# A change to a kernel

A Trainium2 kernel in raw Bass for eight cores. Each change is traced through the code before it is run; then its result is given, and at the end why.

## The inputs

From the reference program:

~~~python
kernel_name = 'mk_sandwich_d1_jaxref_1024_9f6f2f'
~~~

The reference program's inputs, by name, type and shape, before any split over the cores:

~~~text
L0_attn_x: float32 [8, 2048, 1024]
L0_attn_ln1_w: float32 [1024]
L0_attn_ln1_b: float32 [1024]
L0_attn_Wqk: float32 [256, 1024]
L0_attn_bqk: float32 [256]
L0_attn_Wv: float32 [2048, 1024]
L0_attn_bv: float32 [2048]
L0_attn_Wg: float32 [2048, 1024]
L0_attn_bg: float32 [2048]
L0_attn_Wo: float32 [1024, 2048]
L0_attn_bo: float32 [1024]
L0_attn_ln2_w: float32 [1024]
L0_attn_ln2_b: float32 [1024]
L0_attn_gamma: float32 [4, 256]
L0_attn_beta: float32 [4, 256]
L0_attn_pos_emb: float32 [65]
L0_ffn_W_fc: float32 [4096, 1024]
L0_ffn_b_fc: float32 [4096]
L0_ffn_A_fc: float32 [16, 1024]
L0_ffn_B_fc: float32 [4096, 16]
L0_ffn_W_proj: float32 [1024, 4096]
L0_ffn_b_proj: float32 [1024]
L0_ffn_A_proj: float32 [16, 4096]
L0_ffn_B_proj: float32 [1024, 16]
~~~

## The kernel

This version passes the check below. Parts that the changes do not touch are left out, as marked.

~~~python
import math
import numpy as np
import concourse.bass as bass
import concourse.mybir as mybir
from concourse.bass_utils import run_bass_kernel_spmd
F32 = mybir.dt.float32
BF16 = mybir.dt.bfloat16
I32 = mybir.dt.int32
AX = mybir.AxisListType.X
AF = mybir.ActivationFunctionType
OP = mybir.AluOpType
NCORES = 8
T = 2048
D = 1024
DQK = 256
E = 2048
FF = 4096
G = 64
NT = T // 128
ND = D // 128
NF = FF // 128
EPS = 1e-5
PI = math.pi
INV2PI = 1.0 / (2.0 * PI)
PI_LO = float(np.nextafter(np.float32(np.pi), np.float32(0.0)))
LORA_SCALING = 2.0
MAGIC = float(1.5 * 2 ** 23)
RSQRT_BITS = float(0x5f3759df)
PORD = list(range(16, 20)) + list(range(24, 32)) + list(range(16)) + \
    list(range(20, 24))
HEAD_ORDER = (3, 0, 2, 1)
def proj_after(o1):
    return o1 >= 4 and o1 % 3 != 0
NP1 = sum(proj_after(o) for o in range(NF))
class Count:
    def __init__(self):
        self.n = 0
    def up(self):
        self.n += 1
        return 1
def build_nc():
    nc = bass.Bass("TRN2", target_bir_lowering=False)
    dr = lambda name, shape, dt, kind: nc.dram_tensor(name, shape, dt, kind=kind).ap()
    x_h = dr("x", [T, D], F32, "ExternalInput")
    wqk_h = dr("wqk", [128, 8 * DQK], F32, "ExternalInput")
    wv_h = dr("wv", [4, 128, 8 * 512], F32, "ExternalInput")
# ... lines 47 to 61 left out
    scr_q = nc.dram_tensor("scr_q", [2, 128], F32, kind="Internal").ap()
    x2_scr = nc.dram_tensor("scr_x2", [T, D], BF16, kind="Internal").ap()
    KB = 1024
    RU = 16512
    RW = RU + 64 * KB
    RY = RW + 64 * KB
    RX = RY + 32 * KB
    RS = RX + 16 * KB
    RC = RS + 16 * KB
    def at(name, cols, dt, offset):
        return nc.alloc_sbuf_tensor_at(name, [128, cols], dt, offset=offset)
    U = at("U", 32768, BF16, RU)
    H = at("H", 32768, BF16, RU)
    TAB = at("TAB", 32768, BF16, RU)
    ZX = at("ZX", 32768, BF16, RU)
    ANG = at("ANG", 16384, F32, RU)
    TABv = TAB[:, :].rearrange("p (k s c) -> p k s c", k=4, s=16)
    ANGv = ANG[:, :].rearrange("p (k s c) -> p k s c", k=4, s=8)
    TURN = ANGv[:, :, 2, :]
    RND = ANGv[:, :, 3, :]
    M1 = TABv[:, 0:2, 15, :]
    M2 = TABv[:, 2:4, 15, :]
    def u_at(k, ei):
        return U[:, (k * 16 + ei) * 512:(k * 16 + ei + 1) * 512]
    def zx_at(t):
        i = t % 8
        o = ((i // 2) * 16 + 11 + 2 * (i % 2)) * 512
        return ZX[:, o:o + 1024]
    V = at("V", 8192, BF16, RW)
    WA = at("WA", 4096, BF16, RW + 16 * KB)
    WC = at("WC", 4096, BF16, RW + 24 * KB)
    LKT = at("LKT", 4096, BF16, RW + 32 * KB)
    WB = at("WB", 4096, BF16, RW + 40 * KB)
    LQ = at("LQ", 4096, BF16, RW + 48 * KB)
    ATT = at("ATT", 2048, BF16, RW + 56 * KB)
    LINKV = at("LINKV", 1024, BF16, RW + 60 * KB)
    WQK = at("WQK", 2048, BF16, RW + 60 * KB)
    XB = at("XB", 3 * 1024, BF16, RW)
    ZT = at("ZT", 2 * 1024, BF16, RW + 6 * KB)
    OL = at("OL", 1024, BF16, RW + 10 * KB)
    Z2 = at("Z2", 2 * 1024, BF16, RW + 12 * KB)
    WF = WB
    WPJ = at("WPJ", 32 * 1024, BF16, RW)
    WPX = at("WPX", 4 * 1024, BF16, RX)
    WOX = at("WOX", 8 * 1024, BF16, RX)
    def wpj_at(f):
        if 20 <= f < 24:
            return WPX[:, (f - 20) * 1024:(f - 19) * 1024]
        return WPJ[:, f * 1024:(f + 1) * 1024]
    def wo_at(ei):
        if ei < 8:
            return WOX[:, ei * 1024:(ei + 1) * 1024]
        w = WC if ei < 12 else WA
        return w[:, (ei % 4) * 1024:(ei % 4 + 1) * 1024]
    Y = at("Y", 16384, BF16, RY)
    OUT = at("OUT", 2 * 1024, F32, RY)
    X2T = at("X2T", 2 * 1024, BF16, RY + 8 * KB)
    def y_at(h, c, lo, n):
        o = (h * 8 + c) * 1024 + lo
        return Y[:, o:o + n]
    QK = at("QK", 2 * 1024, BF16, RX)
    UB = at("UB", 2 * 1024, BF16, RX + 4 * KB)
    LKF = at("LKF", 1024, BF16, RX + 8 * KB)
    QQ = at("QQ", 1024, BF16, RX + 10 * KB)
    QKK = at("QKK", 1024, BF16, RX + 12 * KB)
    SQ = at("SQ", 256, F32, RX + 14 * KB)
    BPJ = at("BPJ", 1024, BF16, RX + 8 * KB)
    APJ = at("APJ", 1024, BF16, RX + 10 * KB)
    BPJF = at("BPJF", 1024, F32, RX + 12 * KB)
    STG = at("STG", 4 * 1024, F32, RS)
    def stg_at(n):
        return STG[:, (n % 4) * 1024:(n % 4 + 1) * 1024]
    pos = [RC]
    def const(name, cols, dt):
        size = cols * (4 if dt == F32 else 2)
        t = at(name, cols, dt, pos[0])
        pos[0] += (size + 31) // 32 * 32
        return t
# ... lines 140 to 142 left out
    BRW = const("BRW", 1024, BF16)
    BFCT = const("BFCT", 2048, BF16)
    AFC = const("AFC", 256, BF16)
    IDON = const("IDON", 256, BF16)
    IDENT = IDON[:, 0:128]
    ONES = IDON[:, 128:256]
    COLS = const("COLS", 146, F32)
    LN1W = COLS[:, 0:8]
    LN1B = COLS[:, 8:16]
    GAMT = COLS[:, 16:24]
    BETT = COLS[:, 24:32]
    BQK = COLS[:, 32:34]
    BGC = COLS[:, 34:50]
    BFCC = COLS[:, 50:82]
    BIAS64 = COLS[:, 82:146]
    PIDX = const("PIDX", 1, F32)
    FREQ = const("FREQ", 1, F32)
    HPI = const("HPI", 1, F32)
    EPSC = const("EPSC", 1, F32)
    NHALF = const("NHALF", 4, F32)
    E16 = const("E16", 1, F32)
    NE16 = const("NE16", 1, F32)
    PSC = const("PSC", 1, F32)
    ST6 = const("ST6", 4 * 12, F32)
    MV = const("MV", 2 * 8, F32)
    VR = const("VR", 2 * 4, F32)
    RV = const("RV", 2 * 4, F32)
    LA = const("LA", 2 * 4, F32)
    LB = const("LB", 2 * 4, F32)
    NM = const("NM", 2 * 4, F32)
    RY0 = const("RY0", 2 * 4, F32)
    RT = const("RT", 2 * 4, F32)
    RYI = RY0.bitcast(I32)
    VRI = VR.bitcast(I32)
    MXP = const("MXP", 64, F32)
    MXC = const("MXC", 2, F32)
    QS = const("QS", 8, F32)
    QS2 = const("QS2", 8, F32)
    FSC = at("FSC", 2 * 128, F32, RC + 4 * KB)
    T2P = at("T2P", 1024, BF16, RC)
    PP = [nc.alloc_psum_tensor("PP%d" % i, [128, 1024], F32) for i in range(4)]
    def bank(b):
        return PP[b // 2][:, (b % 2) * 512:(b % 2 + 1) * 512]
    sm = nc.alloc_semaphore
# ... lines 187 to 192 left out
    stg_s = [sm("staged%d" % i) for i in range(4)]
    wqk_s = sm("ld_wqk")
    wv_s = [sm("ld_wv%d" % i) for i in range(4)]
# ... lines 196 to 200 left out
    x2l_s = [sm("x2_tile0"), sm("x2_tile1")]
    ot_s = [sm("out_stored0"), sm("out_stored1")]
    idx_s = sm("iotas")
    pv = sm("pool_step")
    rs_s = sm("rsqrt_done")
    ms_s = sm("memsets")
    yTmm_s = sm("yT_mm")
    qkmm_s = sm("qk_mm")
    vmm_s = sm("v_mm")
    gmm_s = sm("gate_mm")
# ... lines 211 to 223 left out
    yev_s = sm("yT_out")
    tab_s = sm("sincos")
    qkev_s = sm("qk_out")
    vev_s = sm("v_out")
    gev_s = sm("gate_out")
# ... lines 229 to 237 left out
    bpj_s = sm("bpj_scaled")
    ofin_s = sm("ffn_ln_out")
    dv = sm("dve_step")
    tabr_s = sm("angles")
    guess_s = sm("rsqrt_guess")
    lnv_s = sm("ln_var")
    lnb_s = sm("ln_coefs")
    zdone_s = sm("z_tile")
    rope_s = sm("rope_done")
    lkev_s = sm("lkT_out")
    att_s = sm("att_done")
# ... lines 249 to 256 left out
    with nc.Block() as block:
        @block.sync
        def _(sp):
            for n in range(NT):
                if n >= 4:
                    sp.wait_ge(zdone_s, n - 3)
                sp.dma_start(out=stg_at(n), in_=x_h[n * 128:(n + 1) * 128, :]
                             ).then_inc(stg_s[n % 4], 16)
            for i in range(64):
                if i < 4:
                    sp.wait_ge(zdone_s, 13 + i)
                else:
                    sp.wait_ge(mx_s, i - 3)
                src = wfc_h[i] if i < 32 else wpj_h[i - 32]
                sp.dma_start(out=stg_at(i), in_=src
                             ).then_inc(stg_s[i % 4], 16)
            def spread_max(r):
                sp.wait_ge(mxs_s, r + 1)
                sp.dma_start(out=scr_q[r:r + 1, :].rearrange("o p -> p o"),
                             in_=MXC[:, r:r + 1]).then_inc(qsc_s[r], 16)
                sp.wait_ge(qsc_s[r], 16)
                sp.dma_start(out=FSC[:, r * 128:(r + 1) * 128],
                             in_=scr_q[r:r + 1, :].broadcast_to([128, 128])
                             ).then_inc(qsc_s[r], 16)
            spread_max(0)
            for o1 in range(4):
                sp.wait_ge(mx_s, 61 + o1)
                sp.dma_start(out=stg_at(o1), in_=wfc_h[o1]
                             ).then_inc(stg_s[o1 % 4], 16)
            spread_max(1)
            order = [("f", o1) for o1 in range(4)]
            for o1 in range(4, NF):
                order.append(("f", o1))
                if proj_after(o1):
                    order.append(("p", sum(proj_after(o) for o in range(o1))))
            order += [("p", i) for i in range(NP1, NF)]
            order += [("f", NF + o1) for o1 in range(NF)]
            for n in range(4, len(order)):
                kind, i = order[n - 4]
                sp.wait_ge(q1_s if kind == "f" else q2_s, i + 1)
                kind, i = order[n]
                src = wfc_h[i % NF] if kind == "f" else wpj_h[PORD[i]]
                sp.dma_start(out=stg_at(n), in_=src
                             ).then_inc(stg_s[n % 4], 16)
        @block.gpsimd
        def _(g):
            k_pv = Count()
            def rsqrt(k):
                o = (k % 2) * 4
                y = RY0[:, o:o + 4]
                r = RT[:, o:o + 4]
                g.wait_ge(guess_s, k + 1)
                if k == 0:
                    g.wait_ge(ms_s, 4)
                g.tensor_tensor(out=RV[:, o:o + 4], in0=VR[:, o:o + 4], in1=NHALF[:, :], op=OP.pow).then_inc(rs_s, 1)
            g.iota(PIDX[:, :], [[1, 1]], channel_multiplier=1,
                   allow_small_or_imprecise_dtypes=True).then_inc(idx_s, 1)
            g.dma_start(out=WQK[:, :], in_=wqk_h).then_inc(wqk_s, 16)
            g.memset(HPI[:, :], PI_LO / 2).then_inc(ms_s, 1)
            g.memset(EPSC[:, :], EPS).then_inc(ms_s, 1)
            for r in range(4):
                g.dma_start(out=BRW[32 * r:32 * r + 1, :],
                            in_=bv_h[r // 2:r // 2 + 1, :]
                            ).then_inc(brw_s, 16)
            g.iota(RND, [[512, 4], [1, 512]], channel_multiplier=0,
                   allow_small_or_imprecise_dtypes=True).then_inc(idx_s, 1)
            g.memset(ATT[:, :], 0.0).then_inc(ms_s, 1)
            g.memset(NHALF[:, :], -0.5).then_inc(ms_s, 1)
            g.wait_ge(stg_s[2], 16)
            g.dma_start(out=WA[:, :], in_=wv_h[0]).then_inc(wv_s[0], 16)
            rsqrt(0)
            g.wait_ge(stg_s[2], 32)
            g.dma_start(out=WB[:, :], in_=wg_h[0]).then_inc(wg_s[0], 16)
            rsqrt(1)
            rsqrt(2)
            g.dma_start(out=WC[:, :], in_=wg_h[1]).then_inc(wg_s[1], 16)
            rsqrt(3)
            g.dma_start(out=LN2W[:, :], in_=ln2w_h).then_inc(ln2_s, 16)
            g.dma_start(out=LN2B[:, :], in_=ln2b_h).then_inc(ln2_s, 16)
            g.dma_start(out=AFC[:, :], in_=afc_h).then_inc(lor_s, 16)
            g.dma_start(out=BFCT[:, :], in_=bfct_h).then_inc(lor_s, 16)
            g.wait_ge(vmm_s, 16)
            g.dma_start(out=WA[:, :], in_=wv_h[1]).then_inc(wv_s[1], 16)
            g.wait_ge(gmm_s, 16)
            g.dma_start(out=WB[:, :], in_=wg_h[2]).then_inc(wg_s[2], 16)
            g.wait_ge(att_s, 4)
            g.dma_start(out=WOX[:, 0:4096], in_=wo_h[0]).then_inc(wo_s, 16)
            g.dma_start(out=WOX[:, 4096:8192], in_=wo_h[1]).then_inc(wo_s, 16)
            g.wait_ge(gmm_s, 32)
            g.dma_start(out=WC[:, :], in_=wv_h[2]).then_inc(wv_s[2], 16)
            g.wait_ge(vmm_s, 32)
            g.dma_start(out=WA[:, :], in_=wg_h[3]).then_inc(wg_s[3], 16)
# ... lines 349 to 391 left out
        def _(pe):
            def lk_transpose(r):
                pe.wait_ge(rope_s, 4 * r + 1)
                for c2 in range(2):
                    if r < 3:
                        pe.wait_ge(yev_s, 8 * r + 15 + c2)
                    elif c2 == 0:
                        pe.wait_ge(att_s, r)
                    else:
                        pe.wait_ge(lkev_s, 2 * r)
                    for tt in range(4):
                        m = pe.matmul(bank(6 + c2)[:, tt * 128:(tt + 1) * 128],
                                      LKF[:, c2 * 512 + tt * 128:
                                          c2 * 512 + (tt + 1) * 128],
                                      IDENT, start=True, stop=True)
                    m.then_inc(lktmm_s, 1)
            def scores(r):
                pe.wait_ge(rope_s, 4 * r + 3)
                pe.wait_ge(lkev_s, 2 * r + 1)
                for p in range(4):
                    for c2 in range(2):
                        m = pe.matmul(bank(6)[:, p * 128:(p + 1) * 128],
                                      QKK[:, c2 * 512 + p * 128:
                                          c2 * 512 + (p + 1) * 128],
                                      QQ[:, c2 * 512 + p * 128:
                                         c2 * 512 + (p + 1) * 128],
                                      start=c2 == 0, stop=c2 == 1)
                m.then_inc(scmm_s, 1)
            def v_chunk(gr, k):
                w = (WA, WA, WC, WB)[gr]
                if k == 0:
                    pe.wait_ge(wv_s[gr], 16)
                row = 64 * (gr // 2)
                col = (gr % 2) * 512
                for pr in range(2):
                    for q in range(2):
                        tt = 2 * pr + q
                        nv = 16 * gr + 4 * k + tt
                        if nv >= 4:
                            pe.wait_ge(vev_s, nv - 3)
                        if gr and k == 0 and tt < 2:
                            pe.wait_ge(lkvev_s, 2 * (gr - 1) + tt + 1)
                        rw = row + 32 * q
                        pe.matmul(bank(tt), ONES[rw:rw + 1, :],
                                  BRW[rw:rw + 1, col:col + 512],
                                  start=True, stop=False)
                    for q in range(2):
                        tt = 2 * pr + q
                        for c in range(ND):
                            m = pe.matmul(
                                bank(tt),
                                y_at(k // 2, c, (k % 2) * 512 + tt * 128, 128),
                                w[:, c * 512:(c + 1) * 512],
                                start=False, stop=c == ND - 1)
                        m.then_inc(vmm_s, 1)
            def gate_item(gr, k, e):
                w = (WB, WC, WB, WA)[gr]
                if k == 0 and e == 0:
                    pe.wait_ge(wg_s[gr], 16)
                ng = 16 * gr + 4 * k + e
                if gr == 0 and e < 2:
                    pe.wait_ge(qkev_s, 2 * k + e + 1)
                else:
                    pe.wait_ge(gev_s, ng - 1)
                for c in range(ND):
                    m = pe.matmul(
                        bank(4 + ng % 2),
                        w[:, c * 512 + e * 128:c * 512 + (e + 1) * 128],
                        y_at(k // 2, c, (k % 2) * 512, 512),
                        start=c == 0, stop=c == ND - 1)
                m.then_inc(gmm_s, 1)
            def gate_chunk(gr, k):
                for e in range(4):
                    gate_item(gr, k, e)
# ... lines 466 to 499 left out
                                      ATT[:, t * 128:(t + 1) * 128],
                                      start=False, stop=p == 3)
                    m.then_inc(pamm_s, 1)
            def y_transpose(k, c):
                if c >= 2:
                    pe.wait_ge(yev_s, 8 * k + c - 1)
                elif c == 0:
                    pe.wait_ge(zdone_s, 4 * k + 4)
                    if k >= 2:
                        pe.wait_ge(att_s, k - 1)
                elif k >= 2:
                    pe.wait_ge(lkev_s, 2 * k - 2)
                if k == 1 and c < 2:
                    pe.wait_ge(yev_s, 7 + c)
                for tt in range(4):
                    m = pe.matmul(
                        bank(6 + c % 2)[:, tt * 128:(tt + 1) * 128],
                        zx_at(4 * k + tt)[:, c * 128:(c + 1) * 128],
                        IDENT, start=True, stop=True)
                m.then_inc(yTmm_s, 1)
            def qk_chunk(k):
                pe.wait_ge(yev_s, 8 * k + 8)
                if k == 0:
                    pe.wait_ge(wqk_s, 16)
                for qc in range(2):
                    if k:
                        pe.wait_ge(gev_s, 4 * (k - 1) + 3 + qc)
                    for c in range(ND):
                        m = pe.matmul(bank(4 + qc),
                                      WQK[:, c * 256 + qc * 128:
                                          c * 256 + (qc + 1) * 128],
                                      y_at(k // 2, c, (k % 2) * 512, 512),
                                      start=c == 0, stop=c == ND - 1)
                    m.then_inc(qkmm_s, 1)
            pe.wait_ge(ld_s, 32)
            pe.wait_ge(ms_s, 3)
            for c in range(ND):
                y_transpose(0, c)
            for k in range(4):
                if k:
                    lk_transpose(k - 1)
# ... lines 541 to 543 left out
                else:
                    pe.wait_ge(brw_s, 64)
                v_chunk(0, k)
                for e in range(4):
                    gate_item(0, k, e)
                    if k < 3:
                        for c in (((), (0, 1), (2, 3, 4), (5, 6, 7))[e]):
                            y_transpose(k + 1, c)
            lk_transpose(3)
            gate_chunk(1, 0)
            scores(3)
            gate_chunk(1, 1)
            gate_chunk(1, 2)
            gate_chunk(1, 3)
            for gr in range(4):
# ... lines 559 to 720 left out
        def _(a):
# ... lines 722 to 730 left out
            def head(r, j):
                hidx = HEAD_ORDER[j]
                n = 4 * r + j
                if n >= 2:
                    a.wait_ge(rope_s, n - 1)
                if j == 0:
                    a.wait_ge(qkev_s, 2 * r + 2)
                for c2 in range(2):
                    q = (r % 2) * 1024 + c2 * 512
                    o = (n % 2) * 1024 + c2 * 512
                    a.activation(out=UB[:, o:o + 512], in_=QK[:, q:q + 512],
                                 func=ident,
                                 bias=BETT[:, 4 * c2 + hidx:4 * c2 + hidx + 1],
                                 scale=GAMT[:, 4 * c2 + hidx:
                                            4 * c2 + hidx + 1]
                                 ).then_inc(ub_s, 1)
            def v_out(gr, k):
                for tt in range(4):
                    n = 16 * gr + 4 * k + tt
                    a.wait_ge(vmm_s, n + 1)
                    t = 4 * k + tt
                    a.activation(out=V[:, t * 512:(t + 1) * 512],
                                 in_=bank(tt), func=AF.Silu
                                 ).then_inc(vev_s, 1)
            def gate_out(gr, k, e0, e1):
                for e in range(e0, e1):
                    n = 16 * gr + 4 * k + e
                    a.wait_ge(gmm_s, n + 1)
                    ei = 4 * gr + e
                    a.activation(out=u_at(k, ei), in_=bank(4 + n % 2),
                                 func=AF.Silu, bias=BGC[:, ei:ei + 1]
                                 ).then_inc(gev_s, 1)
            def y_out(k, c):
                a.wait_ge(yTmm_s, 8 * k + c + 1)
                a.activation(out=y_at(k // 2, c, (k % 2) * 512, 512),
                             in_=bank(6 + c % 2), func=ident,
                             bias=LN1B[:, c:c + 1], scale=LN1W[:, c:c + 1]
                             ).then_inc(yev_s, 1)
            def qk_out(k):
                for qc in range(2):
                    a.wait_ge(qkmm_s, 2 * k + qc + 1)
                    q = (k % 2) * 1024 + qc * 512
                    a.activation(out=QK[:, q:q + 512], in_=bank(4 + qc),
                                 func=AF.Silu, bias=BQK[:, qc:qc + 1]
                                 ).then_inc(qkev_s, 1)
            for c in range(ND):
                y_out(0, c)
            a.wait_ge(tabr_s, 1)
            a.wait_ge(ms_s, 2)
            a.activation(out=TABv[:, :, 9, :], in_=TURN, func=AF.Sin,
                         scale=2 * PI_LO).then_inc(tab_s, 1)
            a.wait_ge(tabr_s, 2)
            for sl in (8, 10):
                a.activation(out=TABv[:, :, sl, :], in_=RND, func=AF.Sin,
                             bias=HPI[:, :], scale=-2 * PI_LO
                             ).then_inc(tab_s, 1)
            for k in range(4):
                qk_out(k)
                head(k, 0)
                head(k, 1)
                v_out(0, k)
                if k < 3:
                    gate_out(0, k, 0, 2)
                    y_out(k + 1, 0)
                    head(k, 2)
                    y_out(k + 1, 1)
                    gate_out(0, k, 2, 3)
                    for c in (2, 3, 4):
                        y_out(k + 1, c)
                    gate_out(0, k, 3, 4)
                    for c in (5, 6, 7):
                        y_out(k + 1, c)
                    head(k, 3)
                else:
                    gate_out(0, k, 0, 4)
                    head(k, 2)
                    gate_out(1, 0, 0, 2)
                    head(k, 3)
                    gate_out(1, 0, 2, 4)
            gate_out(1, 1, 0, 4)
            gate_out(1, 2, 0, 4)
            gate_out(1, 3, 0, 4)
            for gr in range(4):
# ... lines 814 to 874 left out
            def lora1_out(h):
                a.wait_ge(t1mm_s, h + 1)
                a.activation(out=T1[:, :], in_=PP[3][:, :], func=ident,
                             scale=QS[:, 5:6]).then_inc(t1ev_s, 1)
# ... lines 879 to 931 left out
        def _(v):
# ... lines 933 to 935 left out
            def stats(lo, hi, st, mv):
                v.bn_stats(out=ST6[:, st * 12:st * 12 + 6], in_=lo
                           ).then_inc(dv, k_dv.up())
                v.bn_stats(out=ST6[:, st * 12 + 6:st * 12 + 12], in_=hi
                           ).then_inc(dv, k_dv.up())
                v.wait_ge(dv, k_dv.n)
                v.bn_aggr(out=mv, in_=ST6[:, st * 12:st * 12 + 12]
                          ).then_inc(dv, k_dv.up())
            def stage_wait():
                n = staged[0]
                staged[0] += 1
                v.wait_ge(stg_s[n % 4], 16 * (n // 4 + 1))
                return stg_at(n)
            def x_stats(k):
                par = k % 2
                mv3 = MV[:, par * 8:par * 8 + 8].rearrange(
                    "p (t s) -> p t s", s=2)
                for tt in range(4):
                    x = stage_wait()
                    stats(x[:, 0:512], x[:, 512:1024], tt, mv3[:, tt, :])
                o = par * 4
                v.wait_ge(dv, k_dv.n)
                v.tensor_scalar(out=VR[:, o:o + 4], in0=mv3[:, :, 1],
                                scalar1=1.0 + EPS, scalar2=EPS * EPS,
                                op0=OP.mult, op1=OP.add
                                ).then_inc(dv, k_dv.up())
                v.wait_ge(dv, k_dv.n)
                v.tensor_scalar(out=RYI[:, o:o + 4], in0=VRI[:, o:o + 4],
                                scalar1=-0.5, scalar2=RSQRT_BITS, op0=OP.mult,
                                op1=OP.add).then_inc(guess_s, 1)
            def x_norm(k):
                par = k % 2
                o = par * 4
                v.wait_ge(rs_s, k + 1)
                if k >= 2:
                    v.wait_ge(yTmm_s, 8 * (k - 1))
                for tt in range(4):
                    m = MV[:, par * 8 + 2 * tt:par * 8 + 2 * tt + 1]
                    v.tensor_scalar(out=zx_at(4 * k + tt),
                                    in0=stg_at(4 * k + tt), scalar1=m,
                                    scalar2=RV[:, o + tt:o + tt + 1],
                                    op0=OP.subtract, op1=OP.mult
                                    ).then_inc(zdone_s, 1)
            def tables():
                v.wait_ge(idx_s, 2)
                v.wait_ge(freq_s, 1)
                v.tensor_scalar(out=TURN, in0=RND, scalar1=FREQ[:, 0:1],
                                scalar2=INV2PI, op0=OP.mult, op1=OP.mult
                                ).then_inc(dv, k_dv.up())
                v.wait_ge(dv, k_dv.n)
                v.tensor_scalar(out=RND, in0=TURN, scalar1=MAGIC,
                                scalar2=MAGIC, op0=OP.add, op1=OP.subtract
                                ).then_inc(dv, k_dv.up())
                v.wait_ge(dv, k_dv.n)
                v.tensor_tensor(out=TURN, in0=TURN, in1=RND, op=OP.subtract
                                ).then_inc(tabr_s, 1)
                v.wait_ge(tabr_s, 1)
                v.scalar_tensor_tensor(out=RND, in0=TURN, scalar=0.25,
                                       in1=TURN, op0=OP.is_ge,
                                       op1=OP.subtract).then_inc(tabr_s, 1)
            def rope(r, j, d0, d1):
                n = 4 * r + j
                ub = UB[:, (n % 2) * 1024:(n % 2 + 1) * 1024].rearrange(
                    "p (c k) -> p c k", c=2)
                v.wait_ge(ub_s, 2 * n + 2)
                v.wait_ge(rope_s, n)
                v.tensor_mul(out=M1, in0=ub, in1=TABv[:, r, 8:10, :]
                             ).then_inc(dv, k_dv.up())
                v.tensor_mul(out=M2, in0=ub, in1=TABv[:, r, 9:11, :]
                             ).then_inc(dv, k_dv.up())
                v.wait_ge(dv, k_dv.n)
                v.tensor_sub(out=d0, in0=M1[:, 0, :], in1=M1[:, 1, :]
                             ).then_inc(dv, k_dv.up())
                v.tensor_add(out=d1, in0=M2[:, 0, :], in1=M2[:, 1, :]
                             ).then_inc(rope_s, 1)
# ... lines 1011 to 1013 left out
            def rotate(r, j):
                if r == 0 and j == 0:
                    v.wait_ge(tab_s, 3)
                if j == 0:
                    if r:
                        v.wait_ge(lktmm_s, 2 * r)
                    rope(r, 0, LKF[:, 0:512], LKF[:, 512:1024])
                elif j == 1:
                    if r:
                        v.wait_ge(scmm_s, r)
                    rope(r, 1, QQ[:, 0:512], QQ[:, 512:1024])
                elif j == 2:
                    rope(r, 2, QKK[:, 0:512], QKK[:, 512:1024])
                else:
                    rope(r, 3, LQ[:, r * 512:(r + 1) * 512],
                         LQ[:, T + r * 512:T + (r + 1) * 512])
            def lk_out(r):
                for c2 in range(2):
                    v.wait_ge(lktmm_s, 2 * r + c2 + 1)
                    v.tensor_copy(
                        out=LKT3[:, 4 * r:4 * r + 4, c2 * 128:(c2 + 1) * 128],
                        in_=bank(6 + c2).rearrange("p (t k) -> p t k", t=4)
                    ).then_inc(lkev_s, 1)
            def attention(r):
                v.wait_ge(scmm_s, r + 1)
                at3 = ATT[:, r * 512:(r + 1) * 512].rearrange(
                    "p (c k) -> p c k", c=4)
                for hf in range(2):
                    q = slice(64 * hf, 64 * hf + 64)
                    b3 = COLS[q, 82:146].unsqueeze(1).broadcast_to([64, 4, 64])
                    v.scalar_tensor_tensor(
                        out=sq3[q, :, :], in0=pc3[q, :, 64 * hf:64 * hf + 64],
                        scalar=1.0 / G, in1=b3, op0=OP.mult, op1=OP.add
                    ).then_inc(dv, k_dv.up())
                v.wait_ge(dv, k_dv.n)
                v.scalar_tensor_tensor(
                    out=at3[0:64, :, 0:64], in0=sq3[0:64, :, :], scalar=0.0,
                    in1=sq3[0:64, :, :], op0=OP.max, op1=OP.mult
                ).then_inc(dv, k_dv.up())
                v.scalar_tensor_tensor(
                    out=at3[64:128, :, 64:128], in0=sq3[64:128, :, :],
                    scalar=0.0, in1=sq3[64:128, :, :], op0=OP.max,
                    op1=OP.mult).then_inc(att_s, 1)
# ... lines 1057 to 1071 left out
            def gated(gr, k):
                for e in range(4):
                    n = 16 * gr + 4 * k + e
                    u = u_at(k, 4 * gr + e)
                    v.wait_ge(pamm_s, n + 1)
                    v.wait_ge(gev_s, n + 1)
                    v.tensor_tensor(out=u, in0=bank(6 + n % 2), in1=u,
                                    op=OP.mult).then_inc(gt_s, 1)
            def scales(r, qsl):
                v.wait_ge(qsc_s[r], 32)
                v.tensor_reduce(out=qsl[:, 0:1],
                                in_=FSC[:, r * 128:(r + 1) * 128], axis=AX,
                                op=OP.max).then_inc(dv, k_dv.up())
                v.wait_ge(dv, k_dv.n)
                v.reciprocal(out=qsl[:, 1:2], in_=qsl[:, 0:1]
                             ).then_inc(dv, k_dv.up())
                v.tensor_single_scalar(out=qsl[:, 3:4], in_=qsl[:, 0:1],
                                       scalar=1.0 / 127.0, op=OP.mult
                                       ).then_inc(dv, k_dv.up())
                v.wait_ge(dv, k_dv.n)
                v.tensor_single_scalar(out=qsl[:, 2:3], in_=qsl[:, 1:2],
                                       scalar=127.0, op=OP.mult
                                       ).then_inc(dv, k_dv.up())
                v.tensor_tensor(out=qsl[:, 4:5], in0=qsl[:, 3:4],
                                in1=qsl[:, 3:4], op=OP.mult
                                ).then_inc(dv, k_dv.up())
                v.wait_ge(dv, k_dv.n)
                v.tensor_single_scalar(out=qsl[:, 5:6], in_=qsl[:, 2:3],
                                       scalar=LORA_SCALING, op=OP.mult
                                       ).then_inc(qs_s, 1)
                v.wait_ge(qs_s, r + 1)
# ... lines 1103 to 1110 left out
            def quant_fc(n):
                if n >= 4:
                    v.wait_ge(fmm_s, n - 3)
                quantise(QS, WF[:, (n % 4) * 1024:(n % 4 + 1) * 1024], q1_s)
# ... lines 1115 to 1187 left out
            def final_add(t):
                ou = OUT[:, (t % 2) * 1024:(t % 2 + 1) * 1024]
                v.wait_ge(ofin_s, t + 1)
                v.wait_ge(x2l_s[t % 2], 16 * (t // 2 + 1))
                v.tensor_add(out=ou, in0=ou,
                             in1=X2T[:, (t % 2) * 1024:(t % 2 + 1) * 1024]
                             ).then_inc(out_s, 1)
            x_stats(0)
            x_norm(0)
            v.wait_ge(ld_s, 32)
            v.wait_ge(ms_s, 3)
            tables()
            v.tensor_single_scalar(out=E16[:, :], in_=PIDX[:, :], scalar=16.0,
                                   op=OP.is_equal).then_inc(dv, k_dv.up())
            v.wait_ge(dv, k_dv.n)
            v.tensor_scalar(out=NE16[:, :], in0=E16[:, :], scalar1=-1.0,
                            scalar2=1.0, op0=OP.mult, op1=OP.add
                            ).then_inc(dv, k_dv.up())
            for k in range(4):
                if k:
                    lk_out(k - 1)
                if k < 3:
                    x_stats(k + 1)
                if k:
                    attention(k - 1)
                rotate(k, 0)
                if k < 3:
                    x_norm(k + 1)
                for j in range(1, 4):
                    rotate(k, j)
            lk_out(3)
            attention(3)
# ... lines 1220 to 1267 left out
    def by_group(w):
        wt = np.asarray(w).T.reshape(8, 128, 4, 512)
        return ct(wt.transpose(2, 1, 0, 3).reshape(4, 128, 4096))
# ... lines 1271 to 1325 left out
~~~

## The check

Each version is built for the chip and then run in the instruction-level simulator with its race detector on. The run must end, and the outputs must be finite and agree with the reference within bounds. A version can fail by a data race, a semaphore race, a deadlock, NaN or inf, wrong values, a read of memory that it has not written, or a refusal by the build. The simulator fills memory that was never written with NaN and refuses most reads of bytes that still belong to an earlier tile.

## Change 1, to the kernel above

~~~diff
--- before.py
+++ after.py
@@ -5,7 +5,6 @@
 from concourse.bass_utils import run_bass_kernel_spmd
 F32 = mybir.dt.float32
 BF16 = mybir.dt.bfloat16
-I32 = mybir.dt.int32
 AX = mybir.AxisListType.X
 AF = mybir.ActivationFunctionType
 OP = mybir.AluOpType
@@ -25,13 +24,25 @@
 PI_LO = float(np.nextafter(np.float32(np.pi), np.float32(0.0)))
 LORA_SCALING = 2.0
 MAGIC = float(1.5 * 2 ** 23)
-RSQRT_BITS = float(0x5f3759df)
 PORD = list(range(16, 20)) + list(range(24, 32)) + list(range(16)) + \
     list(range(20, 24))
 HEAD_ORDER = (3, 0, 2, 1)
 def proj_after(o1):
     return o1 >= 4 and o1 % 3 != 0
 NP1 = sum(proj_after(o) for o in range(NF))
+GATE_ORDER = [(g, k, e)
+              for g, k in ((0, 0), (0, 1), (1, 0), (0, 2), (1, 1), (0, 3),
+                           (1, 2), (1, 3), (2, 0), (2, 1), (2, 2), (2, 3),
+                           (3, 0), (3, 1), (3, 2), (3, 3))
+              for e in range(4)]
+GATE_AT = {it: n for n, it in enumerate(GATE_ORDER)}
+def gates_beside(k):
+    if k == 0:
+        return []
+    return [(0, k - 1, e) for e in range(4)] + \
+        ([(1, k - 2, e) for e in range(4)] if k > 1 else [])
+def y_count(k, c):
+    return c // 2 + 1 if k == 0 else 8 * k - 4 + c + 1
 class Count:
     def __init__(self):
         self.n = 0
@@ -159,7 +170,6 @@
     FREQ = const("FREQ", 1, F32)
     HPI = const("HPI", 1, F32)
     EPSC = const("EPSC", 1, F32)
-    NHALF = const("NHALF", 4, F32)
     E16 = const("E16", 1, F32)
     NE16 = const("NE16", 1, F32)
     PSC = const("PSC", 1, F32)
@@ -170,10 +180,7 @@
     LA = const("LA", 2 * 4, F32)
     LB = const("LB", 2 * 4, F32)
     NM = const("NM", 2 * 4, F32)
-    RY0 = const("RY0", 2 * 4, F32)
-    RT = const("RT", 2 * 4, F32)
-    RYI = RY0.bitcast(I32)
-    VRI = VR.bitcast(I32)
+    NHALF = const("NHALF", 4, F32)
     MXP = const("MXP", 64, F32)
     MXC = const("MXC", 2, F32)
     QS = const("QS", 8, F32)
@@ -201,7 +208,7 @@
     x2l_s = [sm("x2_tile0"), sm("x2_tile1")]
     ot_s = [sm("out_stored0"), sm("out_stored1")]
     idx_s = sm("iotas")
-    pv = sm("pool_step")
+    turn_s = sm("turns")
     rs_s = sm("rsqrt_done")
     ms_s = sm("memsets")
     yTmm_s = sm("yT_mm")
@@ -238,8 +245,10 @@
     bpj_s = sm("bpj_scaled")
     ofin_s = sm("ffn_ln_out")
     dv = sm("dve_step")
-    tabr_s = sm("angles")
-    guess_s = sm("rsqrt_guess")
+    ang_s = sm("angles")
+    cosa_s = sm("cos_angles")
+    xvar_s = sm("x_var")
+    yd_s = sm("yT_out_vec")
     lnv_s = sm("ln_var")
     lnb_s = sm("ln_coefs")
     zdone_s = sm("z_tile")
@@ -300,44 +309,45 @@
                              ).then_inc(stg_s[n % 4], 16)
         @block.gpsimd
         def _(g):
-            k_pv = Count()
-            def rsqrt(k):
-                o = (k % 2) * 4
-                y = RY0[:, o:o + 4]
-                r = RT[:, o:o + 4]
-                g.wait_ge(guess_s, k + 1)
-                if k == 0:
-                    g.wait_ge(ms_s, 4)
-                g.tensor_tensor(out=RV[:, o:o + 4], in0=VR[:, o:o + 4], in1=NHALF[:, :], op=OP.pow).then_inc(rs_s, 1)
+            def rstd(n, lo, hi):
+                g.wait_ge(xvar_s, n + 1)
+                g.tensor_tensor(out=RV[:, lo:hi], in0=VR[:, lo:hi],
+                                in1=NHALF[:, 0:hi - lo], op=OP.pow
+                                ).then_inc(rs_s, 1)
             g.iota(PIDX[:, :], [[1, 1]], channel_multiplier=1,
                    allow_small_or_imprecise_dtypes=True).then_inc(idx_s, 1)
-            g.dma_start(out=WQK[:, :], in_=wqk_h).then_inc(wqk_s, 16)
+            g.iota(RND, [[512, 4], [1, 512]], channel_multiplier=0,
+                   allow_small_or_imprecise_dtypes=True).then_inc(idx_s, 1)
             g.memset(HPI[:, :], PI_LO / 2).then_inc(ms_s, 1)
             g.memset(EPSC[:, :], EPS).then_inc(ms_s, 1)
+            g.memset(NHALF[:, :], -0.5).then_inc(ms_s, 1)
+            g.wait_ge(ang_s, 2)
+            g.tensor_tensor(out=TURN, in0=TURN, in1=RND, op=OP.subtract
+                            ).then_inc(turn_s, 1)
+            g.wait_ge(ms_s, 3)
+            rstd(0, 0, 2)
+            g.wait_ge(stg_s[2], 16)
+            g.dma_start(out=WQK[:, :], in_=wqk_h).then_inc(wqk_s, 16)
+            g.dma_start(out=WA[:, :], in_=wv_h[0]).then_inc(wv_s[0], 16)
+            rstd(1, 2, 4)
             for r in range(4):
                 g.dma_start(out=BRW[32 * r:32 * r + 1, :],
                             in_=bv_h[r // 2:r // 2 + 1, :]
                             ).then_inc(brw_s, 16)
-            g.iota(RND, [[512, 4], [1, 512]], channel_multiplier=0,
-                   allow_small_or_imprecise_dtypes=True).then_inc(idx_s, 1)
             g.memset(ATT[:, :], 0.0).then_inc(ms_s, 1)
-            g.memset(NHALF[:, :], -0.5).then_inc(ms_s, 1)
-            g.wait_ge(stg_s[2], 16)
-            g.dma_start(out=WA[:, :], in_=wv_h[0]).then_inc(wv_s[0], 16)
-            rsqrt(0)
             g.wait_ge(stg_s[2], 32)
             g.dma_start(out=WB[:, :], in_=wg_h[0]).then_inc(wg_s[0], 16)
-            rsqrt(1)
-            rsqrt(2)
+            rstd(2, 4, 8)
+            rstd(3, 0, 4)
             g.dma_start(out=WC[:, :], in_=wg_h[1]).then_inc(wg_s[1], 16)
-            rsqrt(3)
+            rstd(4, 4, 8)
             g.dma_start(out=LN2W[:, :], in_=ln2w_h).then_inc(ln2_s, 16)
             g.dma_start(out=LN2B[:, :], in_=ln2b_h).then_inc(ln2_s, 16)
             g.dma_start(out=AFC[:, :], in_=afc_h).then_inc(lor_s, 16)
             g.dma_start(out=BFCT[:, :], in_=bfct_h).then_inc(lor_s, 16)
             g.wait_ge(vmm_s, 16)
             g.dma_start(out=WA[:, :], in_=wv_h[1]).then_inc(wv_s[1], 16)
-            g.wait_ge(gmm_s, 16)
+            g.wait_ge(gmm_s, GATE_AT[0, 3, 3] + 1)
             g.dma_start(out=WB[:, :], in_=wg_h[2]).then_inc(wg_s[2], 16)
             g.wait_ge(att_s, 4)
             g.dma_start(out=WOX[:, 0:4096], in_=wo_h[0]).then_inc(wo_s, 16)
@@ -394,7 +404,7 @@
                 pe.wait_ge(rope_s, 4 * r + 1)
                 for c2 in range(2):
                     if r < 3:
-                        pe.wait_ge(yev_s, 8 * r + 15 + c2)
+                        pe.wait_ge(yev_s, y_count(r + 1, 6 + c2))
                     elif c2 == 0:
                         pe.wait_ge(att_s, r)
                     else:
@@ -448,9 +458,9 @@
                 w = (WB, WC, WB, WA)[gr]
                 if k == 0 and e == 0:
                     pe.wait_ge(wg_s[gr], 16)
-                ng = 16 * gr + 4 * k + e
-                if gr == 0 and e < 2:
-                    pe.wait_ge(qkev_s, 2 * k + e + 1)
+                ng = GATE_AT[gr, k, e]
+                if ng in (0, 1, 4, 5, 12, 13):
+                    pe.wait_ge(qkev_s, {0: 4, 4: 6, 12: 8}[ng - e] - 1 + e)
                 else:
                     pe.wait_ge(gev_s, ng - 1)
                 for c in range(ND):
@@ -500,30 +510,44 @@
                                       ATT[:, t * 128:(t + 1) * 128],
                                       start=False, stop=p == 3)
                     m.then_inc(pamm_s, 1)
+            def y_transpose0():
+                for tt in range(4):
+                    pe.wait_ge(zdone_s, tt + 1)
+                    for c in range(ND):
+                        m = pe.matmul(bank(c)[:, tt * 128:(tt + 1) * 128],
+                                      zx_at(tt)[:, c * 128:(c + 1) * 128],
+                                      IDENT, start=True, stop=True)
+                        if tt == 3:
+                            m.then_inc(yTmm_s, 1)
             def y_transpose(k, c):
-                if c >= 2:
-                    pe.wait_ge(yev_s, 8 * k + c - 1)
+                b = 4 + c % 4 if k == 1 else 6 + c % 2
+                if c == 0:
+                    pe.wait_ge(zdone_s, 4 * k + 4)
+                if k == 1:
+                    if c < 2:
+                        pe.wait_ge(qkev_s, c + 1)
+                    elif c >= 4:
+                        pe.wait_ge(yev_s, y_count(1, c - 4))
+                elif c >= 2:
+                    pe.wait_ge(yev_s, y_count(k, c - 2))
                 elif c == 0:
-                    pe.wait_ge(zdone_s, 4 * k + 4)
-                    if k >= 2:
-                        pe.wait_ge(att_s, k - 1)
-                elif k >= 2:
+                    pe.wait_ge(att_s, k - 1)
+                else:
                     pe.wait_ge(lkev_s, 2 * k - 2)
-                if k == 1 and c < 2:
-                    pe.wait_ge(yev_s, 7 + c)
                 for tt in range(4):
                     m = pe.matmul(
-                        bank(6 + c % 2)[:, tt * 128:(tt + 1) * 128],
+                        bank(b)[:, tt * 128:(tt + 1) * 128],
                         zx_at(4 * k + tt)[:, c * 128:(c + 1) * 128],
                         IDENT, start=True, stop=True)
                 m.then_inc(yTmm_s, 1)
             def qk_chunk(k):
-                pe.wait_ge(yev_s, 8 * k + 8)
+                pe.wait_ge(yev_s, y_count(k, 7))
                 if k == 0:
+                    pe.wait_ge(yd_s, 4)
                     pe.wait_ge(wqk_s, 16)
                 for qc in range(2):
-                    if k:
-                        pe.wait_ge(gev_s, 4 * (k - 1) + 3 + qc)
+                    if k >= 2:
+                        pe.wait_ge(gev_s, (3, 11)[k - 2] + qc)
                     for c in range(ND):
                         m = pe.matmul(bank(4 + qc),
                                       WQK[:, c * 256 + qc * 128:
@@ -532,9 +556,7 @@
                                       start=c == 0, stop=c == ND - 1)
                     m.then_inc(qkmm_s, 1)
             pe.wait_ge(ld_s, 32)
-            pe.wait_ge(ms_s, 3)
-            for c in range(ND):
-                y_transpose(0, c)
+            y_transpose0()
             for k in range(4):
                 if k:
                     lk_transpose(k - 1)
@@ -544,15 +566,19 @@
                 else:
                     pe.wait_ge(brw_s, 64)
                 v_chunk(0, k)
-                for e in range(4):
-                    gate_item(0, k, e)
+                items = gates_beside(k)
+                for n, it in enumerate(items):
+                    gate_item(*it)
                     if k < 3:
-                        for c in (((), (0, 1), (2, 3, 4), (5, 6, 7))[e]):
+                        for c in range(n * 8 // len(items),
+                                       (n + 1) * 8 // len(items)):
                             y_transpose(k + 1, c)
+                if k == 0:
+                    for c in range(ND):
+                        y_transpose(1, c)
             lk_transpose(3)
-            gate_chunk(1, 0)
+            gate_chunk(0, 3)
             scores(3)
-            gate_chunk(1, 1)
             gate_chunk(1, 2)
             gate_chunk(1, 3)
             for gr in range(4):
@@ -754,7 +780,7 @@
                                  ).then_inc(vev_s, 1)
             def gate_out(gr, k, e0, e1):
                 for e in range(e0, e1):
-                    n = 16 * gr + 4 * k + e
+                    n = GATE_AT[gr, k, e]
                     a.wait_ge(gmm_s, n + 1)
                     ei = 4 * gr + e
                     a.activation(out=u_at(k, ei), in_=bank(4 + n % 2),
@@ -762,8 +788,9 @@
                                  ).then_inc(gev_s, 1)
             def y_out(k, c):
                 a.wait_ge(yTmm_s, 8 * k + c + 1)
+                b = c if k == 0 else 4 + c % 4 if k == 1 else 6 + c % 2
                 a.activation(out=y_at(k // 2, c, (k % 2) * 512, 512),
-                             in_=bank(6 + c % 2), func=ident,
+                             in_=bank(b), func=ident,
                              bias=LN1B[:, c:c + 1], scale=LN1W[:, c:c + 1]
                              ).then_inc(yev_s, 1)
             def qk_out(k):
@@ -773,13 +800,13 @@
                     a.activation(out=QK[:, q:q + 512], in_=bank(4 + qc),
                                  func=AF.Silu, bias=BQK[:, qc:qc + 1]
                                  ).then_inc(qkev_s, 1)
-            for c in range(ND):
-                y_out(0, c)
-            a.wait_ge(tabr_s, 1)
-            a.wait_ge(ms_s, 2)
+            a.wait_ge(turn_s, 1)
             a.activation(out=TABv[:, :, 9, :], in_=TURN, func=AF.Sin,
                          scale=2 * PI_LO).then_inc(tab_s, 1)
-            a.wait_ge(tabr_s, 2)
+            for c in range(0, ND, 2):
+                y_out(0, c)
+            a.wait_ge(ms_s, 1)
+            a.wait_ge(cosa_s, 1)
             for sl in (8, 10):
                 a.activation(out=TABv[:, :, sl, :], in_=RND, func=AF.Sin,
                              bias=HPI[:, :], scale=-2 * PI_LO
@@ -789,25 +816,21 @@
                 head(k, 0)
                 head(k, 1)
                 v_out(0, k)
-                if k < 3:
-                    gate_out(0, k, 0, 2)
-                    y_out(k + 1, 0)
-                    head(k, 2)
-                    y_out(k + 1, 1)
-                    gate_out(0, k, 2, 3)
-                    for c in (2, 3, 4):
-                        y_out(k + 1, c)
-                    gate_out(0, k, 3, 4)
-                    for c in (5, 6, 7):
-                        y_out(k + 1, c)
-                    head(k, 3)
-                else:
-                    gate_out(0, k, 0, 4)
-                    head(k, 2)
-                    gate_out(1, 0, 0, 2)
-                    head(k, 3)
-                    gate_out(1, 0, 2, 4)
-            gate_out(1, 1, 0, 4)
+                if k == 0:
+                    head(0, 2)
+                    for c in range(ND):
+                        y_out(1, c)
+                    head(0, 3)
+                items = gates_beside(k)
+                for n, (gr, kk, e) in enumerate(items):
+                    gate_out(gr, kk, e, e + 1)
+                    if n in (1, 3):
+                        head(k, 2 + n // 2)
+                    if k < 3:
+                        for c in range(n * 8 // len(items),
+                                       (n + 1) * 8 // len(items)):
+                            y_out(k + 1, c)
+            gate_out(0, 3, 0, 4)
             gate_out(1, 2, 0, 4)
             gate_out(1, 3, 0, 4)
             for gr in range(4):
@@ -946,53 +969,55 @@
                 staged[0] += 1
                 v.wait_ge(stg_s[n % 4], 16 * (n // 4 + 1))
                 return stg_at(n)
-            def x_stats(k):
+            def x_stats(k, t0, t1, n, lo=0):
                 par = k % 2
                 mv3 = MV[:, par * 8:par * 8 + 8].rearrange(
                     "p (t s) -> p t s", s=2)
-                for tt in range(4):
+                for tt in range(t0, t1):
                     x = stage_wait()
                     stats(x[:, 0:512], x[:, 512:1024], tt, mv3[:, tt, :])
-                o = par * 4
-                v.wait_ge(dv, k_dv.n)
-                v.tensor_scalar(out=VR[:, o:o + 4], in0=mv3[:, :, 1],
-                                scalar1=1.0 + EPS, scalar2=EPS * EPS,
-                                op0=OP.mult, op1=OP.add
-                                ).then_inc(dv, k_dv.up())
-                v.wait_ge(dv, k_dv.n)
-                v.tensor_scalar(out=RYI[:, o:o + 4], in0=VRI[:, o:o + 4],
-                                scalar1=-0.5, scalar2=RSQRT_BITS, op0=OP.mult,
-                                op1=OP.add).then_inc(guess_s, 1)
-            def x_norm(k):
+                if n is not None:
+                    o = par * 4
+                    v.wait_ge(dv, k_dv.n)
+                    v.tensor_scalar(out=VR[:, o + lo:o + t1],
+                                    in0=mv3[:, lo:t1, 1],
+                                    scalar1=1.0 + EPS, scalar2=EPS * EPS,
+                                    op0=OP.mult, op1=OP.add
+                                    ).then_inc(xvar_s, 1)
+            def x_norm(k, t0, t1, n):
                 par = k % 2
                 o = par * 4
-                v.wait_ge(rs_s, k + 1)
-                if k >= 2:
+                v.wait_ge(rs_s, n + 1)
+                if k >= 2 and t0 == 0:
                     v.wait_ge(yTmm_s, 8 * (k - 1))
-                for tt in range(4):
+                for tt in range(t0, t1):
                     m = MV[:, par * 8 + 2 * tt:par * 8 + 2 * tt + 1]
                     v.tensor_scalar(out=zx_at(4 * k + tt),
                                     in0=stg_at(4 * k + tt), scalar1=m,
                                     scalar2=RV[:, o + tt:o + tt + 1],
                                     op0=OP.subtract, op1=OP.mult
                                     ).then_inc(zdone_s, 1)
-            def tables():
+            def y_out0(c):
+                v.wait_ge(yTmm_s, c + 1)
+                v.tensor_scalar(out=y_at(0, c, 0, 512), in0=bank(c),
+                                scalar1=LN1W[:, c:c + 1],
+                                scalar2=LN1B[:, c:c + 1],
+                                op0=OP.mult, op1=OP.add).then_inc(yd_s, 1)
+            def angles():
                 v.wait_ge(idx_s, 2)
                 v.wait_ge(freq_s, 1)
                 v.tensor_scalar(out=TURN, in0=RND, scalar1=FREQ[:, 0:1],
                                 scalar2=INV2PI, op0=OP.mult, op1=OP.mult
-                                ).then_inc(dv, k_dv.up())
-                v.wait_ge(dv, k_dv.n)
+                                ).then_inc(ang_s, 1)
+                v.wait_ge(ang_s, 1)
                 v.tensor_scalar(out=RND, in0=TURN, scalar1=MAGIC,
                                 scalar2=MAGIC, op0=OP.add, op1=OP.subtract
-                                ).then_inc(dv, k_dv.up())
-                v.wait_ge(dv, k_dv.n)
-                v.tensor_tensor(out=TURN, in0=TURN, in1=RND, op=OP.subtract
-                                ).then_inc(tabr_s, 1)
-                v.wait_ge(tabr_s, 1)
+                                ).then_inc(ang_s, 1)
+            def cos_angles():
+                v.wait_ge(turn_s, 1)
                 v.scalar_tensor_tensor(out=RND, in0=TURN, scalar=0.25,
                                        in1=TURN, op0=OP.is_ge,
-                                       op1=OP.subtract).then_inc(tabr_s, 1)
+                                       op1=OP.subtract).then_inc(cosa_s, 1)
             def rope(r, j, d0, d1):
                 n = 4 * r + j
                 ub = UB[:, (n % 2) * 1024:(n % 2 + 1) * 1024].rearrange(
@@ -1074,7 +1099,7 @@
                     n = 16 * gr + 4 * k + e
                     u = u_at(k, 4 * gr + e)
                     v.wait_ge(pamm_s, n + 1)
-                    v.wait_ge(gev_s, n + 1)
+                    v.wait_ge(gev_s, GATE_AT[gr, k, e] + 1)
                     v.tensor_tensor(out=u, in0=bank(6 + n % 2), in1=u,
                                     op=OP.mult).then_inc(gt_s, 1)
             def scales(r, qsl):
@@ -1192,28 +1217,38 @@
                 v.tensor_add(out=ou, in0=ou,
                              in1=X2T[:, (t % 2) * 1024:(t % 2 + 1) * 1024]
                              ).then_inc(out_s, 1)
-            x_stats(0)
-            x_norm(0)
+            angles()
+            x_stats(0, 0, 2, 0)
+            x_stats(0, 2, 3, None)
+            x_norm(0, 0, 2, 0)
+            x_stats(0, 3, 4, 1, 2)
+            x_norm(0, 2, 4, 1)
             v.wait_ge(ld_s, 32)
-            v.wait_ge(ms_s, 3)
-            tables()
+            for c in range(1, ND, 2):
+                y_out0(c)
+            cos_angles()
             v.tensor_single_scalar(out=E16[:, :], in_=PIDX[:, :], scalar=16.0,
                                    op=OP.is_equal).then_inc(dv, k_dv.up())
             v.wait_ge(dv, k_dv.n)
             v.tensor_scalar(out=NE16[:, :], in0=E16[:, :], scalar1=-1.0,
                             scalar2=1.0, op0=OP.mult, op1=OP.add
                             ).then_inc(dv, k_dv.up())
-            for k in range(4):
-                if k:
-                    lk_out(k - 1)
+            v.wait_ge(ms_s, 4)
+            x_stats(1, 0, 2, None)
+            rotate(0, 0)
+            x_stats(1, 2, 4, 2)
+            rotate(0, 1)
+            x_norm(1, 0, 4, 2)
+            rotate(0, 2)
+            rotate(0, 3)
+            for k in range(1, 4):
+                lk_out(k - 1)
                 if k < 3:
-                    x_stats(k + 1)
-                if k:
-                    attention(k - 1)
-                rotate(k, 0)
+                    x_stats(k + 1, 0, 4, k + 2)
+                attention(k - 1)
                 if k < 3:
-                    x_norm(k + 1)
-                for j in range(1, 4):
+                    x_norm(k + 1, 0, 4, k + 2)
+                for j in range(4):
                     rotate(k, j)
             lk_out(3)
             attention(3)
~~~

### Trace

**Step 1. The diff, in order.**
- Constants: `I32` and `RSQRT_BITS` go. `GATE_ORDER`, `GATE_AT`, `gates_beside` and `y_count` arrive.
- Const area: `NHALF` moves. `RY0`, `RT` and the int views `RYI` and `VRI` go.
- Semaphores: `pv`, `tabr_s`, `guess_s` go. `turn_s`, `ang_s`, `cosa_s`, `xvar_s`, `yd_s` arrive.
- Pool: `rstd(n, lo, hi)` replaces `rsqrt`. Pool also does the TURN subtraction, the loads move, and the WB reload waits on `GATE_AT[0,3,3] + 1`.
- PE: `lk_transpose`, `gate_item`, `y_transpose0`, `y_transpose`, `qk_chunk` and the main loop get new banks and counts.
- ACT: `gate_out`, `y_out`, the Sin order and the main loop change.
- DVE: `x_stats`, `x_norm`, `y_out0`, `angles`, `cos_angles`, the wait in `gated` and the main order change.

**Step 2. Start-up chain.** Could Pool, DVE and ACT wait in a circle? Pool issues both iotas (`idx_s` 2) and three memsets, then waits `ang_s` 2. DVE `angles()` needs `idx_s` 2 and `freq_s` 1, and its two operations raise `ang_s` to 2. Pool subtracts and raises `turn_s`, which releases the first Sin. The writer of FREQ is in left-out lines, so its own waits are not visible. Nothing printed makes it depend on the blocked part.

**Step 3. TURN and RND hazards.** DVE overwrites RND in `cos_angles` only after `turn_s` 1, when Pool has finished reading it. ACT reads RND after `cosa_s` 1. TURN is only read by both engines after `turn_s`. In 1 KiB slots, TURN is 4–5, RND 6–7, the tables 8–10, zx 11–14 and M 15, so early `x_norm(0)` writes touch neither angle buffer. Pool's operands are all fp32 SBUF, which GPSIMD can access.

**Step 4. Memset counts.** `ms_s` now means HPI 1, EPSC 2, NHALF 3, ATT 4. ACT waits only for 1; is a later EPSC read unordered? Pool itself waits `ms_s` 3 before `rstd(0)`. Then DVE, the only reader of EPSC, waits for `rs_s`, so EPSC is ordered. PE lost its wait for ATT, but DVE has `v.wait_ge(ms_s, 4)` before any attention write, and `att_s` carries that on. Pool reaches the ATT memset after `rstd(1)`, whose `xvar_s` 2 comes from DVE before that wait.

**Step 5. Statistics.**
- `x_stats(0,0,2,0)` writes VR 0:2, `xvar_s` 1.
- `x_stats(0,2,3,None)` writes only MV for tile 2.
- `x_stats(0,3,4,1,2)` writes VR 2:4 from `mv3[:, 2:4, 1]` after the `dv` wait, `xvar_s` 2.
- Tile group 1 gives `x_stats(1,2,4,2)` with `lo=0`: VR 4:8, `xvar_s` 3.
- Groups 2 and 3 use n = 3 and 4.

Pool's ranges are 0:2, 2:4, 4:8, 0:4, 4:8, an exact match. Rewriting RV 0:4 in `rstd(3)` waits `xvar_s` 4, incremented after `x_norm(0)` on the FIFO Vector queue. VR's reuse follows DVE's earlier `rs_s` waits. `x_norm(2)` overwrites zx 0..3 after `yTmm_s` 8; `x_norm(3)` waits 16.

**Step 6. First transposes.** `y_transpose0` fills banks 0–7, 128 columns per tile, and increments at `tt == 3` for each c, eight in all. `start=True` clears bits and not data, by the Trainium skill's PSUM page, and nothing accumulates, so columns 0–383 survive. ACT reads banks 0, 2, 4, 6 and DVE 1, 3, 5, 7, each after `yTmm_s` c+1, while PE has moved to other banks. `y_out0` has one PSUM input, fp32 scalars and an SBUF output, which is legal. LN1W and LN1B follow `ld_s` 32.

**Step 7. Reuse of all eight banks.** `v_chunk(0,0)` has no wait for nv < 4, though banks 0–3 are no longer fresh. Is that a collision? `qk_chunk(0)` is PE's preceding Y consumer, placed by its call before V; its exact call sits in lines 541–543. It waits `y_count(0,7)` = 4 and `yd_s` 4, all eight evacuations. The placement is supported by ACT's order: `qk_out(k)` precedes `v_out(0,k)`. With that, banks 0–3 are free.

**Step 8. `y_transpose(1,c)`.** Banks are 4,5,6,7,4,5,6,7. c = 0,1 wait `qkev_s` 1,2. c = 2,3 use banks 6,7, drained by step 7's waits. c = 4..7 wait `yev_s` 5..8, the counts of c = 0..3, since four even evictions came first. `qk_chunk(1)` waits 12, covering banks 4 and 5. `lk_transpose(0)` waits 11 and 12, for c = 6 in bank 6 and c = 7 in bank 7.

**Step 9. Gate numbering.** Numbers: (0,0) 0–3, (0,1) 4–7, (1,0) 8–11, (0,2) 12–15, (1,1) 16–19, (0,3) 20–23, (1,2) 24–27, (1,3) 28–31. PE and ACT both run that order. ng 0,1 wait `qkev_s` 3,4; ng 4,5 wait 5,6; ng 12,13 wait 7,8. `qk_chunk(2)` waits `gev_s` 3,4 and `qk_chunk(3)` 11,12, the last gates in banks 4,5. ng 8 waits `wg_s[1]`, which covers WC, then `gev_s` 7. For gr 2 and 3, `GATE_AT` equals 16gr+4k+e, so unseen calls keep their meaning.

**Step 10. Weight and U lifetimes.** WB is reloaded after `gmm_s` 24, past gate (0,3,3) at 23. WC waits 32, past all of group 1. Group 1 outputs go to slots 4–7, over TURN and RND. The first is written by ACT at k = 2, after `cosa_s` and after its own Sin reads, which DVE's wait for `tab_s` 3 and ACT's later `rope_s` waits order, so the bytes are dead. `gated` waits `GATE_AT + 1`, the exact eviction.

**Step 11. Deadlock at k = 0 and 1.** `x_norm(1)` follows `rotate(0,1)`, which needs heads 0 and 1, both before `v_out`. ACT then runs `head(0,2)` (`rope_s` 1), `y_out(1,*)`, `head(0,3)`. PE transposes need `zdone_s` 8, available without heads 2 or 3. At k = 1, DVE does `lk_out(0)`, statistics, `attention(0)`, `x_norm(2)`, then rotations. ACT's `head(1,2)` waits `rope_s` 5 after `gate_out(0,0,1)`; `rotate(1,0)` needs head (1,0), `lktmm_s` 2 and `rope_s` 4, not head (1,2). PE and ACT take c = 0,1 | 2,3 | 4,5 | 6,7 alike.

**Step 12. Deadlock at k = 2, 3 and the tail.** With eight items, heads 2 and 3 fall at n = 1 and 3. `y_transpose(3,0)` needs `zdone_s` 16 and `att_s` 2, from `attention(1)` and `x_norm(3)`; `rs_s` 5 needs only `xvar_s` 5. At the tail, `lk_transpose(3)` needs `rope_s` 13, `att_s` 3 and `lkev_s` 6. `scores(3)` needs 15 and `lkev_s` 7. Nothing closes a circle.

**Step 13. Weighing.** The riskiest new access is PE's unguarded first V write to banks 0–3 after the spread-out transposes. `pe.wait_ge(yd_s, 4)` together with `y_count(k, 7)` closes it. What remains is left-out code that might use a removed name or hold an old count; no printed line shows one. The forecast is a pass.

Verdict before the run: it passes the check (chance of passing: 88 in 100).

### Result

The version passed the check. It also gave the right result on a Trainium2 chip.

## Why change 1 passed

A near version read memory that it had not written, or went out of bounds:

~~~text
RuntimeError: Attempt to read data for sbuf tensor VR_94 (id: 57) accessed memory that's partially uninitialized
~~~

From that version to this one:

~~~diff
--- before.py
+++ after.py
@@ -970,5 +970,5 @@
                 v.wait_ge(stg_s[n % 4], 16 * (n // 4 + 1))
                 return stg_at(n)
-            def x_stats(k, t0, t1, n):
+            def x_stats(k, t0, t1, n, lo=0):
                 par = k % 2
                 mv3 = MV[:, par * 8:par * 8 + 8].rearrange(
@@ -979,5 +979,4 @@
                 if n is not None:
                     o = par * 4
-                    lo = 0 if k else t0
                     v.wait_ge(dv, k_dv.n)
                     v.tensor_scalar(out=VR[:, o + lo:o + t1],
@@ -1223,5 +1222,5 @@
             x_stats(0, 2, 3, None)
             x_norm(0, 0, 2, 0)
-            x_stats(0, 3, 4, 1)
+            x_stats(0, 3, 4, 1, 2)
             x_norm(0, 2, 4, 1)
             v.wait_ge(ld_s, 32)
~~~

The place where the near version broke is the split of the first variance batch. Pool's `rstd(1, 2, 4)` reads VR columns 2 and 3 in one `tensor_tensor`. Tile 2's statistics come from `x_stats(0, 2, 3, None)`, which writes MV but skips the VR write. The later call must therefore fill both columns.

In this version `x_stats(0, 3, 4, 1, 2)` passes `lo=2`, so `out=VR[:, o + lo:o + t1]` covers 2:4 from `in0=mv3[:, lo:t1, 1]`. The line `v.wait_ge(dv, k_dv.n)` waits for both tiles' aggregates, and `xvar_s` 2 then releases Pool.

The near version computed `lo = 0 if k else t0`. Its call `x_stats(0, 3, 4, 1)` gave `lo` = 3 and wrote column 3 only, yet still raised `xvar_s`. Column 2 had no writer before Pool read 2:4. That fits the message "accessed memory that's partially uninitialized" on `VR_94`. The message does not name the reader; `rstd(1, 2, 4)` is the likely one.

The deciding rule comes from the code and the message: every column that a release covers must be written before it. The semaphore count was right in both versions, and only the width differed. In the kernel before the change, one write of `VR[:, o:o + 4]` covered all four tiles.

The trace in hindsight. The forecast was right. Step 5 decided it: it matched the VR writes 0:2, 2:4, 4:8 against Pool's reads and noted `lo` in both odd calls. Step 3 is false where it says "TURN is only read by both engines after `turn_s`": in `angles()` DVE reads TURN as `in0` after `v.wait_ge(ang_s, 1)`, before `turn_s` rises. The order still holds, because Pool waits `ang_s` 2. Step 13 ranked the PSUM bank reuse as riskiest and did not single out the VR columns. Step 2 rested on FREQ's unseen writer and step 7 on the left-out `qk_chunk` call; the pass shows neither doubt became a failure.

To carry over. When a batched statistic is split so that some calls skip the write, compare the columns written before each semaphore increment with the columns the released instruction reads, not only the counts.
